# A change to a kernel

A Trainium2 kernel in raw Bass. Each change is traced through the code before it is run; then its result is given, and at the end why.

## The inputs

The reference program's inputs, by name, type and shape:

~~~text
x: float32 [4, 512, 512]
ctx_512: float32 [4, 512, 128]
mask_SxS2_bk1: bool [512, 512]
mask_BxS2_bf0: bool [4, 512]
L0_xattn_Wq: float32 [128, 128]
L0_xattn_bq: float32 [128]
L0_xattn_Wk: float32 [128, 128]
L0_xattn_bk: float32 [128]
L0_ffn_router_w: float32 [512, 8]
L0_ffn_gate_up_w: float32 [8, 512, 512]
L0_ffn_down_w: float32 [8, 256, 512]
L0_ffn_shared_gate_w: float32 [512, 256]
L0_ffn_shared_up_w: float32 [512, 256]
L0_ffn_shared_down_w: float32 [256, 512]
~~~

## The kernel

This version passes the check below. Parts that the changes do not touch are left out, as marked.

~~~python
import numpy as np
import concourse.bass as bass
from concourse import mybir
from contextlib import ExitStack
P = 128
B, S, D, H = 4, 512, 512, 128
T = B * S
TILES = T // P
RT = S // P
KC = D // P
E, K, I = 8, 2, 256
IC = I // P
SHARED = 0
CH = 2
ROUTED = (K * T + E * (P - 1)) // P
JOBS = TILES + ROUTED
EPS = 1e-5
SCALING = float(H) ** -0.5
# ... lines 19 to 23 left out
TS = 3
LAG = 2
AHEAD = 2
ROW = D + E
CHUNKS = 3 * (E + 1)
EARLY = 3 * (E - 1)
NC = K * TILES
CAREFUL = 8
READY = EARLY + 1
FIRST = TILES - LAG
def build(nc, x, ctx, mask, kpad, wq, bq, wk, bk, router_w, gate_up_w, down_w, sg_w, su_w, sd_w, out):
    f32r = mybir.dt.float32r
    f32, bf16, i32, u8 = mybir.dt.float32, mybir.dt.bfloat16, mybir.dt.int32, mybir.dt.uint8
    ALU, ACT, X = mybir.AluOpType, mybir.ActivationFunctionType, mybir.AxisListType.X
# ... lines 38 to 42 left out
    with stack:
        def sem(name):
            return stack.enter_context(nc.semaphore(name))
        def sems(name, n=XS):
            return [sem(f"{name}{i}") for i in range(n)]
        top_of = [(nc.sbuf_base + 31) // 32 * 32]
        size = {f32: 4, f32r: 4, bf16: 2, i32: 4, u8: 1}
        def at(offset, name, shape, dt=f32):
            return nc.alloc_sbuf_tensor_at(name, shape, dt, offset=offset, align_bytes=32)
        def new(name, shape, dt=f32):
            offset = top_of[0]
            top_of[0] = (offset + int(np.prod(shape[1:])) * size[dt] + 31) // 32 * 32
            assert top_of[0] <= nc.sbuf_usable_end
            return at(offset, name, shape, dt)
        def here():
            return top_of[0]
        gu_hi_at = here()
        gu_hi = new("gu_hi", [P, E + 1, KC, 2 * I], f32r)
        dn_hi_at = here()
        dn_hi = new("dn_hi", [P, E + 1, IC, D], f32r)
        gu_lo_at = here()
        gu_lo = new("gu_lo", [P, E + 1, KC, 2 * I], bf16)
        dn_lo_at = here()
        dn_lo = new("dn_lo", [P, E + 1, IC, D], bf16)
        ctx_in = at(gu_hi_at + 6 * 8192, "ctx_in", [P, TILES, H])
        qkT = at(gu_hi_at + 7 * 8192, "qkT", [P, 2 * T])
        ctxT = at(dn_hi_at + 6 * 4096, "ctxT", [P, 2, S])
        mask_pen = at(dn_hi_at + 7 * 4096, "mask_pen", [P, RT, S], bf16)
        kpad_pen = at(dn_hi_at + 8 * 4096, "kpad_pen", [P, B, S], bf16)
        mask_in = at(gu_lo_at + 6 * 4096, "mask_in", [P, RT, S], u8)
        kpad_in = at(gu_lo_at + 6 * 4096 + 2048, "kpad_in", [P, B, S], u8)
        xn = at(gu_lo_at + 7 * 4096, "xn", [P, XS, D])
        wqk = at(dn_lo_at + 6 * 2048, "wqk", [P, 2, H])
        wqkT = at(dn_lo_at + 6 * 2048 + 1024, "wqkT", [P, 2, H])
        pen = at(dn_lo_at + 7 * 2048, "pen", [P, XS, S], bf16)
        x_hi_at = here()
        x_hi = new("x_hi", [P, TS, KC, P], f32r)
        x_lo_at = here()
# ... lines 81 to 83 left out
        h = new("h", [P, 2, I])
        h_hi = new("h_hi", [P, 2, IC, P], f32r)
        h_lo = new("h_lo", [P, 2, IC, P], f32r)
        h_bf = new("h_bf", [P, 2, IC, P], bf16)
# ... lines 88 to 93 left out
        y = at(x2_at, "y", [P, XS, D])
        xg = at(xin_at, "xg", [P, XS, ROW])
        arena = [x2_at + XS * D * 4]
        def old(name, shape, dt=f32):
            offset = arena[0]
            arena[0] = (offset + int(np.prod(shape[1:])) * size[dt] + 31) // 32 * 32
            assert arena[0] <= xin_at + XS * D * 4
            return at(offset, name, shape, dt)
        oh = old("oh", [P, K, TILES * E])
        eq_at = arena[0]
        eq = old("eq", [P, TILES, E])
        lgs = old("lgs", [P, TILES, E])
        both = at(eq_at, "both", [P, K, TILES * E])
        both2_at = arena[0]
        both2 = old("both2", [P, K, TILES * E])
        amap = at(both2_at, "amap", [P, 2, ROUTED])
        tok = at(both2_at + 320, "tok", [P, ROUTED])
        hole = at(both2_at + 480, "hole", [P, ROUTED])
        place = old("place", [P, TILES, E])
# ... lines 113 to 121 stand in the diff
        iotap = new("iotap", [P, P], bf16)
        idx8 = new("idx8", [P, E])
        k128 = new("k128", [P, TILES])
        jcol = new("jcol", [P, ROUTED])
        jlow = new("jlow", [P, CAREFUL], i32)
        tok1 = new("tok1", [P, 1])
        pidx = new("pidx", [P, ROUTED + 1])
        turns16 = new("turns16", [P, ROUTED + 1])
        jexpert = new("jexpert", [P, ROUTED], i32)
        jgather = new("jgather", [P, ROUTED], i32)
        jscatter = new("jscatter", [P, ROUTED], i32)
        jneed = new("jneed", [P, XS - 1, ROUTED], i32)
        efl = new("efl", [P, ROUTED])
        ohs = at(x_bf_at + 1024, "ohs", [P, (TILES + 2) * E], bf16)
        p8 = at(x_bf_at + 1024 + 288, "p8", [P, TILES, E])
        top = new("top", [P, K, TILES])
        best = new("best", [P, TILES])
        pexp = new("pexp", [P, TILES, E])
        slot = new("slot", [P, NC], i32)
        job = new("job", [P, NC], i32)
        row = new("row", [P, NC], i32)
# ... lines 143 to 149 stand in the diff
        rw_lo = new("rw_lo", [P, KC, E], bf16)
        bqk = new("bqk", [P, 2])
        mhalf = new("mhalf", [P, 2])
        bn = new("bn", [P, XS, 2, 6])
        mv = new("mv", [P, XS, 2, 2])
        ve = new("ve", [P, XS, 2])
        rstd = new("rstd", [P, XS, 2])
        nmr = new("nmr", [P, XS])
        rowmax = new("rowmax", [P, XS])
        nbias = new("nbias", [P, XS])
        rowsum = new("rowsum", [P, XS])
        rinv = new("rinv", [P, XS])
        spent = new("spent", [P, 1])
        zeros = at(x2_at + (X2S - 1) * D * 4, "zeros", [P, D])
        qT = qkT[:, 0:T]
        kT = qkT[:, T:2 * T]
# ... lines 166 to 172 stand in the diff
        ps_logit = bank[7][:, 0:TILES * E]
        ps_rank = bank[7][:, TILES * E:(2 * TILES + 1) * E]
        ps_map = bank[7][:, (2 * TILES + 1) * E:(2 * TILES + 1) * E + 2 * ROUTED]
        def ps_g(n):
# ... lines 177 to 182 stand in the diff
        ld_w, ld_b, ld_ctx0, ld_ctx, ld_mask, ld_rw = (
            sem("ld_w"), sem("ld_b"), sem("ld_ctx0"), sem("ld_ctx"), sem("ld_mask"), sem("ld_rw"))
        ld_x, ld_st, st_xn, st_y = sems("ld_x"), sems("ld_st", 3), sems("st_xn"), sems("st_y", X2S)
        gt_xg, add_y = sems("gt_xg"), sems("add_y")
        st_trash, st_p8 = sem("st_trash"), sem("st_p8")
        c_ident, c_half, c_table, zero_s = sem("c_ident"), sem("c_half"), sem("c_table"), sem("zero_s")
        hi_s, lo_s, rwhi_s, rwlo_s = sem("hi_s"), sem("lo_s"), sem("rwhi_s"), sem("rwlo_s")
        bq_ready, wT_ps, wT_ready, ctxT_ps, ctxT_ready, proj_ps, proj_ready = (
            sem("bq_ready"), sem("wT_ps"), sem("wT_ready"), sem("ctxT_ps"), sem("ctxT_ready"), sem("proj_ps"),
            sem("proj_ready"))
        pen_ready, pen_s = sem("pen_ready"), sem("pen_s")
        score_ps, raw_s, max_s, nbias_s, exp_s, rinv_s, x2_s = (
            sem("score_ps"), sem("raw_s"), sem("max_s"), sem("nbias_s"), sem("exp_s"), sem("rinv_s"), sem("x2_s"))
        bn1_s, bn2_s, mv1_s, mv2_s, ve_s, rstd_s, nmr_s, xn_s = (
            sem("bn1_s"), sem("bn2_s"), sem("mv1_s"), sem("mv2_s"), sem("ve_s"), sem("rstd_s"), sem("nmr_s"), sem("xn_s"))
        xT_ps, xhi_s, xbf_s, xlo_s, logit_ps = (
            sem("xT_ps"), sem("xhi_s"), sem("xbf_s"), sem("xlo_s"), sem("logit_ps"))
# ... lines 200 to 207 stand in the diff
        gu_src = gate_up_w.rearrange("e (k p) f -> e p k f", p=P)
        dn_src = down_w.rearrange("e (k p) d -> e p k d", p=P)
        def third(pair, c):
            place, i = c // 3, c % 3
            return pair[0][:, place, CH * i:CH * (i + 1), :] if i < 2 else pair[1][:, place]
        def chunks(s):
            return range(2 * s, 2 * s + 2) if s < 6 else range(s + 6, s + 7) if s < TILES - 1 else range(0)
        def stored_xn(t):
            return 16 * (t // XS + 1)
        def stored_y(t):
            return 16 * (t // X2S + 1)
        @block.sync
        def _(sp):
# ... lines 221 to 228 left out
            for i in range(2):
                for half, w in enumerate((sg_w, su_w)):
                    sp.dma_start(stage[:, i, :, half * I:(half + 1) * I],
# ... lines 232 to 260 left out
            sp.wait_ge(p8_s, 2)
            sp.dma_start(xn_dram.rearrange("(t p) d -> p t d", p=P)[:, :, D:ROW], p8[:]).then_inc(st_p8, 16)
            for t in range(FIRST - 2, TILES):
                y_store(t)
            for c in range(EARLY + 4, CHUNKS):
                weights(c)
        @block.gpsimd
        def _(pool):
            steps = [0]
            def then(ins):
                steps[0] += 1
                ins.then_inc(pool_step, 1)
                pool.wait_ge(pool_step, steps[0])
            g = nc.gpsimd
            def iota(dst, pattern, base_, mult):
                return g.iota(dst, pattern=pattern, base=base_, channel_multiplier=mult,
                              allow_small_or_imprecise_dtypes=True)
            then(g.memset(ident[:], 0.0))
            g.affine_select(out=ident[:], in_=ident[:], compare_op=ALU.not_equal, fill=1.0, base=0,
# ... lines 280 to 282 left out
            def inv_std(r, first, end, number):
                g.tensor_scalar(ve[:, r, first:end], mv[:, r, first:end, 1], EPS, None, ALU.add).then_inc(ve_s, 1)
# ... lines 285 to 289 left out
            def pair_inv_std(s):
# ... lines 291 to 295 left out
                if s < TILES - 1:
                    g.tensor_scalar(nmr[:, s % XS:s % XS + 1], mv[:, s % XS, 0, 0:1], rstd[:, s % XS, 0:1], -1.0,
                                    ALU.mult, ALU.mult).then_inc(nmr_s, 1)
            def penalty(t):
                if t >= XS:
                    pool.wait_ge(max_s, t - XS + 1)
                g.tensor_tensor(pen[:, t % XS, :], mask_pen[:, t % RT, :], kpad_pen[:, t // RT, :],
                                ALU.add).then_inc(pen_s, 1)
# ... lines 304 to 314 left out
            g.dma_start(out_t[TILES:TILES + XS].rearrange("r p d -> p r d"),
                        zeros[:].unsqueeze(1).to_broadcast([P, XS, D])).then_inc(st_trash, 16)
# ... lines 317 to 325 left out
            for s in range(TILES):
# ... lines 327 to 332 left out
                pair_inv_std(s)
                for c in chunks(s)[1:]:
                    low_part(c)
                if s == 4:
                    iota(idx8[:], [[-1, E]], E, 0)
                    iota(k128[:], [[P, TILES]], 0, 0)
                    iota(iotap[:], [[1, P]], 0, 0)
                if s == 5:
                    iota(jcol[:], [[1, ROUTED]], 0, 0)
                    iota(jcolb[:], [[1, ROUTED]], 0, 0)
                    iota(tok1[:], [[0, 1]], 1, 1)
# ... lines 344 to 351 stand in the diff
                    g.affine_select(out=triangle[:], in_=triangle[:], compare_op=ALU.is_gt, fill=0.0, base=0,
                                    pattern=[[1, P]], channel_multiplier=-1).then_inc(c_table, 1)
            pool.wait_ge(pexp_s, TILES)
            g.tensor_scalar(p8[:], pexp[:], BIG, 1.0, ALU.min, ALU.add).then_inc(p8_s, 1)
            def gather(n):
                r = n % XS
                if n < TILES + XS:
                    pool.wait_ge(table_s, 1)
                else:
                    pool.wait_ge(h_s, n - XS + 1)
                g.indirect_dma_start(
# ... lines 363 to 365 left out
            def needed(n, d):
                return pool.value_load(jneed[0:1, d - 1, n - TILES:n - TILES + 1], min_val=16,
                                       max_val=16 * (ROUTED // XS + 1))
            def scatter(n):
# ... lines 370 to 373 left out
                for d in range(1, XS):
                    if not first:
                        pool.wait_ge(add_y[(n - d) % XS], need[d - 1])
                    elif n - d >= TILES:
                        pool.wait_ge(add_y[(n - d) % XS], 16 * ((n - d - TILES) // XS + 1))
                g.indirect_dma_start(
                    out=out, out_offset=bass.IndirectOffsetOnAxis(ap=jscatter[:, n - TILES:n - TILES + 1], axis=0),
                    in_=y[:, r, :], in_offset=None, bounds_check=T + XS * P - 1, compute_op=ALU.add).then_inc(add_y[r], 16)
# ... lines 382 to 391 left out
            pool.wait_ge(scatter_s, 1)
            pool.wait_ge(need_s, XS - 1)
            for n in range(TILES, JOBS):
                if n + XS < JOBS:
# ... lines 396 to 399 left out
            for n in range(JOBS - XS, JOBS):
                pool.wait_ge(add_y[n % XS], 16 * ((n - TILES) // XS + 1))
        @block.scalar
        def _(act):
# ... lines 404 to 410 left out
            def ctx_copy(b):
# ... lines 412 to 414 left out
                a.copy(ctxT[:, b % 2, :], ps_ctxT[:]).then_inc(ctxT_ready, 1)
# ... lines 416 to 424 left out
            def high_part(c):
                act.wait_ge(ld_st[c % 3], 16 * (c // 3 + (2 if c % 3 < 2 else 1)))
                a.copy(third((gu_hi, dn_hi), c), stage[:, c % 3]).then_inc(hi_s, 1)
            def half_tanh(n):
                act.wait_ge(g_ps, n + 1)
                if n >= 2:
                    act.wait_ge(hT_ps, n - 1)
                a.activation(h[:, n % 2, :], ps_g(n)[:, 0:I], ACT.Tanh, scale=0.5).then_inc(act_s, 1)
            def x_high(n):
                act.wait_ge(xT_ps, n + 1)
                if n >= TS:
                    act.wait_ge(g_ps, n - TS + 1)
                    act.wait_ge(logit_ps, min(n - TS + 1, TILES))
                a.copy(x_hi[:, n % TS], rows_T(n)).then_inc(xhi_s, 1)
                a.copy(x_bf[:, n % TS], rows_T(n)).then_inc(xbf_s, 1)
            def h_high(n):
# ... lines 441 to 447 stand in the diff
                act.wait_ge(logit_ps, t + 1)
                a.activation(pexp[:, t, :], ps_logit[:, E * t:E * (t + 1)], ACT.Exp, scale=-1.0).then_inc(pexp_s, 1)
            def normal(s):
                act.wait_ge(nmr_s, s + 1)
                if s >= XS:
                    act.wait_ge(st_xn[s % XS], stored_xn(s - XS))
                    act.wait_ge(xT_ps, s - XS + 1)
                a.activation(xn[:, s % XS, :], x2[:, s % X2S, :], ACT.Identity, bias=nmr[:, s % XS:s % XS + 1],
                             scale=rstd[:, s % XS, 0:1]).then_inc(xn_s, 1)
            act.wait_ge(wT_ps, 1)
            a.copy(wqkT[:].rearrange("p w o -> p (w o)"), ps_wT[:, 0:2 * H]).then_inc(wT_ready, 1)
            ctx_copy(0)
            act.wait_ge(ld_b, 32)
            a.mul(bqk[:, 0:1], bqk[:, 0:1], SCALING).then_inc(bq_ready, 1)
# ... lines 462 to 465 left out
            a.copy(rw_hi[:], rw[:]).then_inc(rwhi_s, 1)
            def late_high(c):
                if c % 3 < 2:
                    act.wait_ge(score_ps, TILES)
# ... lines 470 to 472 left out
            for s in range(TILES):
# ... lines 474 to 485 left out
                if s >= 1:
                    x_high(s - 1)
                if s < TILES - 1:
                    if j >= 0:
                        h_high(j)
                        chosen_exp(j)
                    if s == TILES - 2:
                        late_high(EARLY)
            chosen_exp(FIRST - 1)
            h_high(FIRST - 1)
            x_high(TILES - 1)
            chosen_exp(TILES - 2)
            late_high(EARLY + 1)
            late_high(EARLY + 2)
# ... lines 500 to 512 stand in the diff
            act.wait_ge(map_ps, 4)
            a.copy(amap[:].rearrange("p a j -> p (a j)"), ps_map).then_inc(map_s, 1)
            def silu(n):
                e = act.value_load(jexpert[0:1, n - TILES:n - TILES + 1], min_val=1, max_val=E)
                act.wait_ge(g_ps, n + 1)
                act.wait_ge(hT_ps, n - 1)
                a.activation(h[:, n % 2, :], ps_g(n)[:, 0:I], ACT.Silu,
                             scale=xg[:, n % XS, bass.ds(e + (D - 1), 1)]).then_inc(act_s, 1)
# ... lines 521 to 532 stand in the diff
            h_high(JOBS - 1)
        @block.vector
        def _(dve):
            v = nc.vector
            def x_stats(t):
                r = (t - AHEAD) % XS
                dve.wait_ge(ld_x[t % XS], 16 * (t // XS + 1))
                v.bn_stats(bn[:, r, 1, :], xin[:, t % XS, :]).then_inc(bn1_s, 1)
            def x_mean(t):
                r = (t - AHEAD) % XS
                dve.wait_ge(bn1_s, t + 1)
                v.bn_aggr(mv[:, r, 1, :], bn[:, r, 1, :]).then_inc(mv1_s, 1)
# ... lines 545 to 550 left out
            def raw_scores(t):
                dve.wait_ge(score_ps, t + 1)
                dve.wait_ge(mv1_s, t + 1)
                v.scalar_tensor_tensor(ps_score[t % 2][:], xin[:, t % XS, :], mv[:, (t - AHEAD) % XS, 1, 0:1],
                                       ps_score[t % 2][:], ALU.subtract, ALU.mult).then_inc(raw_s, 1)
            def mask_and_max(t):
                dve.wait_ge(raw_s, t + 1)
                dve.wait_ge(pen_s, t + 1)
                v.tensor_tensor_reduce(out=ps_score[t % 2][:], in0=ps_score[t % 2][:], in1=pen[:, t % XS, :], scale=1.0,
                                       scalar=MASKED / 2, op0=ALU.add, op1=ALU.max,
                                       accum_out=rowmax[:, t % XS:t % XS + 1]).then_inc(max_s, 1)
            def neg_max(t):
                dve.wait_ge(max_s, t + 1)
                dve.wait_ge(rstd_s, t + 1)
                v.tensor_scalar(nbias[:, t % XS:t % XS + 1], rowmax[:, t % XS:t % XS + 1],
                                rstd[:, (t - AHEAD) % XS, 1:2], -1.0, ALU.mult, ALU.mult).then_inc(nbias_s, 1)
# ... lines 567 to 569 left out
            def residual(t):
# ... lines 571 to 573 left out
                elif t == X2S - 1:
                    dve.wait_ge(st_trash, 16)
                v.scalar_tensor_tensor(x2[:, t % X2S, :], ps_score[t % 2][:], rinv[:, t % XS:t % XS + 1],
                                       xin[:, t % XS, :], ALU.mult, ALU.add).then_inc(x2_s, 1)
            def x_low(n):
                dve.wait_ge(xbf_s, n + 1)
                if n >= TS:
                    dve.wait_ge(g_ps, n - TS + 1)
                    dve.wait_ge(logit_ps, min(n - TS + 1, TILES))
                v.tensor_tensor(x_lo[:, n % TS], rows_T(n), x_hi[:, n % TS].bitcast(f32), ALU.subtract).then_inc(xlo_s, 1)
            def h_low(n):
# ... lines 585 to 591 stand in the diff
                v.scalar_tensor_tensor(h[:, n % 2, :], h[:, n % 2, :], 1.0, ps_g(n)[:, 0:I], ALU.add,
                                       ALU.mult).then_inc(sm_s, 1)
                dve.wait_ge(sm_s, n + 1)
                v.scalar_tensor_tensor(h[:, n % 2, :], ps_g(n)[:, I:2 * I], 0.5, h[:, n % 2, :], ALU.mult,
                                       ALU.mult).then_inc(h_s, 1)
            def y_shared(n):
                dve.wait_ge(y_ps, n + 1)
                dve.wait_ge(xn_s, n + 1)
                v.tensor_tensor(x2[:, n % X2S, :], ps_y(n)[:], x2[:, n % X2S, :], ALU.add).then_inc(y_s, 1)
            dve.wait_ge(ld_mask, 32)
            v.tensor_scalar(mask_pen[:], mask_in[:], MASKED, None, ALU.mult).then_inc(pen_ready, 1)
            x_stats(0)
            x_mean(0)
            v.tensor_scalar(kpad_pen[:], kpad_in[:], MASKED, None, ALU.mult).then_inc(pen_ready, 1)
# ... lines 606 to 609 left out
            for s in range(TILES):
# ... lines 611 to 616 left out
                if j >= 1:
                    h_low(j - 1)
# ... lines 619 to 627 left out
                if s < TILES - 1:
# ... lines 629 to 632 left out
                    if s >= 1:
                        x_low(s - 1)
            steps = [0]
            def then(ins):
                steps[0] += 1
                ins.then_inc(dve_step, 1)
                dve.wait_ge(dve_step, steps[0])
            def wide(column, shape):
                return column.unsqueeze(2).to_broadcast(shape)
            def fetch(part, first, end):
                dve.wait_ge(logit_ps, end)
                if part == 0:
                    dve.wait_ge(pexp_s, end)
                    dve.wait_ge(st_y[(TILES - X2S) % X2S], stored_y(TILES - X2S))
                else:
                    dve.wait_ge(pexp_s, end - 1)
                    dve.wait_ge(st_y[(TILES - X2S + 1) % X2S], stored_y(TILES - X2S + 1))
                v.tensor_copy(lgs[:, first:end, :].rearrange("p t e -> p (t e)"), ps_logit[:, E * first:E * end]).then_inc(lgs_s, 1)
                dve.wait_ge(lgs_s, part + 1)
            def choose(k, first, end):
                n = end - first
                src = lgs[:, first:end, :]
                ids = idx8[:].unsqueeze(1).to_broadcast([P, n, E])
                chosen = oh[:, k].rearrange("p (t e) -> p t e", e=E)[:, first:end, :]
                then(v.tensor_reduce(top[:, k, first:end], src, X, ALU.max))
                then(v.tensor_tensor(eq[:, first:end, :], src, wide(top[:, k, first:end], [P, n, E]), ALU.is_equal))
                then(v.tensor_tensor(eq[:, first:end, :], eq[:, first:end, :], ids, ALU.mult))
                then(v.tensor_reduce(best[:, first:end], eq[:, first:end, :], X, ALU.max))
                then(v.tensor_tensor(chosen, ids, wide(best[:, first:end], [P, n, E]), ALU.is_equal))
                if k == 0:
                    then(v.scalar_tensor_tensor(src, chosen, -BIG, src, ALU.mult, ALU.add))
            def chosen_sum():
                dve.wait_ge(g_ps, FIRST)
                v.memset(ohs[:, 0:E], 0.0)
                v.memset(ohs[:, (TILES + 1) * E:], 0.0)
                v.tensor_tensor(ohs[:, E:(TILES + 1) * E], oh[:, 0], oh[:, 1], ALU.add).then_inc(ohs_s, 1)
            def last_normal():
                t = TILES - 1
                dve.wait_ge(rstd_s, t + AHEAD + 1)
                dve.wait_ge(st_xn[t % XS], stored_xn(t - XS))
                dve.wait_ge(xT_ps, t - XS + 1)
                v.tensor_scalar(xn[:, t % XS, :], x2[:, t % X2S, :], mv[:, t % XS, 0, 0:1], rstd[:, t % XS, 0:1],
                                ALU.subtract, ALU.mult).then_inc(xn_s, 1)
            def weights_of_choices():
                dve.wait_ge(p8_s, 1)
                v.reciprocal(p8[:], p8[:]).then_inc(p8_s, 1)
# ... lines 679 to 687 stand in the diff
                then(v.tensor_tensor(both2[:], oh[:], place[:].rearrange("p t e -> p (t e)").unsqueeze(1).to_broadcast(
                    [P, K, TILES * E]), ALU.mult))
                with nc.allow_low_precision("whole numbers"):
                    then(v.tensor_reduce(slot[:], both2[:].rearrange("p k (t e) -> p (k t) e", e=E), X, ALU.add))
                v.tensor_scalar(job[:], slot[:], 7, None, ALU.logical_shift_right)
                then(v.tensor_scalar(row[:], slot[:], P - 1, None, ALU.bitwise_and))
# ... lines 694 to 714 stand in the diff
                for d in range(1, XS):
                    then(v.tensor_tensor(other[:, d - 1, d:], efl[:, d:], efl[:, 0:ROUTED - d], ALU.not_equal))
                    v.scalar_tensor_tensor(jneed[:, d - 1, d:], other[:, d - 1, d:], 16.0, turns16[:, 0:ROUTED - d],
                                           ALU.mult, ALU.add).then_inc(need_s, 1)
            def tables():
# ... lines 720 to 733 stand in the diff
            choose(0, FIRST, TILES)
            choose(1, FIRST, TILES)
            chosen_sum()
            weights_of_choices()
            count()
            place_of_choice()
            job_of_choice()
            row_of_choice(0)
# ... lines 742 to 754 stand in the diff
            y_shared(TILES - 1)
            def gated(n):
                e = dve.value_load(jexpert[0:1, n - TILES:n - TILES + 1], min_val=1, max_val=E)
                dve.wait_ge(act_s, n + 1)
                v.scalar_tensor_tensor(h[:, n % 2, :], ps_g(n)[:, I:2 * I], xg[:, n % XS, bass.ds(e + (D - 1), 1)],
                                       h[:, n % 2, :], ALU.mult, ALU.mult).then_inc(h_s, 1)
            def y_routed(n):
                dve.wait_ge(y_ps, n + 1)
                if n < TILES + XS:
                    dve.wait_ge(st_y[n % XS], 16 * ((TILES - 1 - n % XS) // X2S + 1))
                else:
# ... lines 766 to 776 stand in the diff
            h_low(JOBS - 1)
            y_routed(JOBS - 1)
        @block.tensor
        def _(pe):
            tn = nc.tensor
            def ctx_transpose(b):
                pe.wait_ge(ld_ctx if b else ld_ctx0, 16)
                if b:
                    pe.wait_ge(ctxT_ready, b)
                for r in range(RT):
                    last = tn.transpose(ps_ctxT[:, r * P:(r + 1) * P], ctx_in[:, b * RT + r, :], ident[:])
                last.then_inc(ctxT_ps, 1)
            def projections(b):
# ... lines 790 to 792 left out
                for w in range(2):
                    if b:
                        pe.wait_ge(proj_ready, 2 * b - 1 + w)
                    tn.matmul(ps_proj[w][:], wqkT[:, w, :], ctxT[:, b % 2, :], start=True, stop=True).then_inc(proj_ps, 1)
            def scores(t):
# ... lines 798 to 800 left out
                tn.matmul(ps_score[t % 2][:], qT[:, t * P:(t + 1) * P], kT[:, (t // RT) * S:(t // RT + 1) * S], start=True,
                          stop=True).then_inc(score_ps, 1)
            def xn_transpose(t):
# ... lines 804 to 807 left out
                for k in range(KC):
                    last = tn.transpose(ps_xT[0][:, k * P:(k + 1) * P], xn[:, t % XS, k * P:(k + 1) * P], ident[:])
                last.then_inc(xT_ps, 1)
            def logits(t):
                if t == 0:
                    pe.wait_ge(rwlo_s, 1)
                else:
                    pe.wait_ge(pexp_s, t)
# ... lines 816 to 818 left out
                for k in range(KC):
                    tn.matmul(dst, x_bf[:, t % TS, k, :], rw_lo[:, k, :], start=(k == 0), stop=False)
                for k in range(KC):
                    tn.matmul(dst, x_lo[:, t % TS, k, :], rw_hi[:, k, :], start=False, stop=False)
                for k in range(KC):
                    last = tn.matmul(dst, x_hi[:, t % TS, k, :], rw_hi[:, k, :], start=False, stop=(k == KC - 1))
                last.then_inc(logit_ps, 1)
            def gate_up_high(n, e):
# ... lines 827 to 829 left out
                elif n > TILES + 1:
                    pe.wait_ge(h_s, n - 1)
                elif n:
                    pe.wait_ge(h_s, min(n, TILES))
                for k in range(KC):
                    tn.matmul(ps_g(n)[:], x_hi[:, n % TS, k, :], gu_hi[:, e, k, :], start=(k == 0), stop=False)
            def gate_up_low(n, e):
                pe.wait_ge(xbf_s, n + 1)
                for k in range(KC):
                    tn.matmul(ps_g(n)[:], x_bf[:, n % TS, k, :], gu_lo[:, e, k, :], start=False, stop=False)
            def gate_up_rest(n, e):
                pe.wait_ge(xlo_s, n + 1)
                for k in range(KC):
                    last = tn.matmul(ps_g(n)[:], x_lo[:, n % TS, k, :], gu_hi[:, e, k, :], start=False, stop=(k == KC - 1))
# ... lines 844 to 854 stand in the diff
                if n == FIRST - 1:
                    pe.wait_ge(x2_s, TILES)
                elif n >= FIRST:
                    pe.wait_ge(y_s, n - 1)
                elif n:
                    pe.wait_ge(y_s, n)
                for c in range(IC):
                    tn.matmul(ps_y(n)[:], h_hi[:, n % 2, c, :], dn_hi[:, e, c, :], start=(c == 0), stop=False)
                pe.wait_ge(hbf_s, n + 1)
                for c in range(IC):
                    tn.matmul(ps_y(n)[:], h_bf[:, n % 2, c, :], dn_lo[:, e, c, :], start=False, stop=False)
                pe.wait_ge(hlo_s, n + 1)
                for c in range(IC):
                    last = tn.matmul(ps_y(n)[:], h_lo[:, n % 2, c, :], dn_hi[:, e, c, :], start=False, stop=(c == IC - 1))
                last.then_inc(y_ps, 1)
            def ranks():
                pe.wait_ge(ohs_s, 1)
                pe.wait_ge(c_table, 1)
                tn.matmul(ps_rank, ones[:], ohs[:, 0:(TILES + 1) * E], start=True, stop=False)
                for d in range(2, TILES + 1):
                    tn.matmul(ps_rank[:, d * E:], ones[:], ohs[:, E:(TILES + 2 - d) * E], start=False, stop=False)
                last = tn.matmul(ps_rank, triangle[:], ohs[:, E:], start=False, stop=True)
                last.then_inc(rank_ps, 1)
            def job_rows(part):
# ... lines 879 to 885 stand in the diff
                for _ in range(count):
                    tn.transpose(bank[2][:, 0:P], ident[:], ident[:])
            pe.wait_ge(c_ident, 1)
            pe.wait_ge(ld_w, 32)
            for w in range(2):
                last = tn.transpose(ps_wT[:, w * H:(w + 1) * H], wqk[:, w, :], ident[:])
            last.then_inc(wT_ps, 1)
            ctx_transpose(0)
            projections(0)
            ctx_transpose(1)
            scores(0)
            for s in range(TILES):
# ... lines 898 to 904 left out
                if j >= 0:
                    gate_up_high(j, SHARED)
                    gate_up_low(j, SHARED)
                    gate_up_rest(j, SHARED)
                if j >= 1:
                    down(j - 1, SHARED)
# ... lines 911 to 913 left out
                    scores(s + 1)
                if 0 <= j < FIRST - 1:
                    h_transpose(j)
                    logits(j)
            logits(FIRST - 1)
            h_transpose(FIRST - 1)
            gate_up_high(TILES - 2, SHARED)
            xn_transpose(TILES - 1)
            pe.wait_ge(lgs_s, 1)
            logits(TILES - 2)
            gate_up_low(TILES - 2, SHARED)
# ... lines 925 to 945 stand in the diff
                if n > TILES + 1:
                    pe.wait_ge(xbf_s, n - 1)
                    pe.wait_ge(xlo_s, n - 1)
                elif n == TILES:
                    pe.wait_ge(xbf_s, TILES)
                    pe.wait_ge(xlo_s, TILES)
# ... lines 952 to 973 stand in the diff
                before = e
            h_transpose(JOBS - 1)
            down(JOBS - 1, before)
_INS = ['x', 'ctx_512', 'mask_SxS2_bk1', 'mask_BxS2_bf0', 'L0_xattn_Wq', 'L0_xattn_bq', 'L0_xattn_Wk',
        'L0_xattn_bk', 'L0_ffn_router_w', 'L0_ffn_gate_up_w', 'L0_ffn_down_w', 'L0_ffn_shared_gate_w',
        'L0_ffn_shared_up_w', 'L0_ffn_shared_down_w']
def kernel(**inputs):
    import concourse.bacc as _bacc
    from concourse.bass_utils import run_bass_kernel_spmd as _run
    nc = _bacc.Bacc("TRN2", target_bir_lowering=False, num_devices=1, dynamic_dma_scratch_size=SCRATCH)
    arrays, args = {}, []
# ... lines 985 to 992 left out
~~~

## The check

Each version is built for the chip and then run in the instruction-level simulator with its race detector on. The run must end, and the outputs must be finite and agree with the reference within bounds. A version can fail by a data race, a semaphore race, a deadlock, NaN or inf, wrong values, a read of memory that it has not written, or a refusal by the build. The simulator fills memory that was never written with NaN and refuses most reads of bytes that still belong to an earlier tile. The race detector takes semaphore waits and drains, with what follows from them, as order. Queue order serves between TensorE's matmuls and transposes, except in the row-tile case below; on another engine it does not order a compute instruction's write after an earlier compute instruction's read, whatever the distance. It also counts as data races, when nothing orders them, two engines on one PSUM bank and 32-partition quadrant, reads included; two matmuls from different row tiles of one tiling mode into one bank and quadrant; and two Pool instructions in which different Q7 cores both read or both write the same 16 partitions, the cores being counted from each operand's start partition. A wait on an engine's compute instruction covers its earlier compute instructions. Most reads of SBUF or PSUM bytes last written under another tensor's name are refused, padding included.

## Change 1, to the kernel above

~~~diff
--- before.py
+++ after.py
@@ -113,9 +113,11 @@
         other = at(arena[0], "other", [P, XS - 1, ROUTED])
         cmp = old("cmp", [P, E, TILES])
         ecmp = old("ecmp", [P, ROUTED, E], bf16)
-        G = old("G", [P, NC, ROUTED], bf16)
-        R = old("R", [P, NC, 2, ROUTED], bf16)
-        OB = [at(x_hi_at + 2048, "OB0", [P, NC // 4, P], bf16), at(x_lo_at + 2048, "OB1", [P, NC // 4, P], bf16)]
+        G = old("G", [P, ROUTED, NC], bf16)
+        R = old("R", [P, 2, ROUTED, NC], bf16)
+        OB = [at(x_hi_at + 2048, "OB0", [P, P, NC // 4], bf16), at(x_lo_at + 2048, "OB1", [P, P, NC // 4], bf16)]
+        rows_wide = at(gu_hi_at + 8 * 8192, "rows_wide", [P, P, NC // 4], bf16)
+        jobs_wide = at(gu_hi_at + 8 * 8192 + 2048, "jobs_wide", [P, ROUTED, NC], bf16)
         ident = new("ident", [P, P])
         ones = new("ones", [P, P], bf16)
         triangle = new("triangle", [P, P], bf16)
@@ -143,7 +145,8 @@
         rowf = new("rowf", [P, NC], bf16)
         jobf = new("jobf", [P, NC], bf16)
         jcolb = new("jcolb", [P, ROUTED], bf16)
-        ntile = [new(f"ntile{i}", [P, 4 + E]) for i in range(4)]
+        ntile = new("ntile", [P, 4 + E])
+        ends = new("ends", [P, E])
         base = new("base", [P, E])
         rw = new("rw", [P, KC, E])
         rw_hi = new("rw_hi", [P, KC, E], f32r)
@@ -166,7 +169,6 @@
         bank = [stack.enter_context(nc.psum_tensor(f"bank{i}", [P, 512], f32)) for i in range(8)]
         ps_score = bank[0:2]
         ps_xT = bank[2:4]
-        ps_hT = bank[5]
         ps_wT = bank[3]
         ps_ctxT = bank[4]
         ps_proj = bank[5:7]
@@ -177,6 +179,8 @@
             return bank[0] if n >= TILES - 1 and n % 2 else bank[4]
         def ps_y(n):
             return bank[1] if n >= FIRST - 1 and n % 2 else bank[6]
+        def ps_hT(n):
+            return bank[7] if n == TILES - 1 else bank[5]
         def rows_T(n):
             src = ps_xT[n % 2 if n >= TILES else 0]
             return src[:].rearrange("p (k t) -> p k t", k=KC)
@@ -200,8 +204,8 @@
         g_ps, act_s, sm_s, h_s, hT_ps, hhi_s, hbf_s, hlo_s, y_ps, y_s = (
             sem("g_ps"), sem("act_s"), sem("sm_s"), sem("h_s"), sem("hT_ps"), sem("hhi_s"), sem("hbf_s"), sem("hlo_s"),
             sem("y_ps"), sem("y_s"))
-        lgs_s, pexp_s, p8_s, ohs_s, rank_ps, G_s, R0_s, R1_s, OB_s, map_ps, map_s, expert_s, row_s, table_s, scatter_s, need_s = (
-            sem("lgs_s"), sem("pexp_s"), sem("p8_s"), sem("ohs_s"), sem("rank_ps"), sem("G_s"), sem("R0_s"), sem("R1_s"),
+        lgs_s, wide_s, pexp_s, p8_s, ohs_s, rank_ps, G_s, R0_s, R1_s, OB_s, map_ps, map_s, expert_s, row_s, table_s, scatter_s, need_s = (
+            sem("lgs_s"), sem("wide_s"), sem("pexp_s"), sem("p8_s"), sem("ohs_s"), sem("rank_ps"), sem("G_s"), sem("R0_s"), sem("R1_s"),
             sem("OB_s"), sem("map_ps"), sem("map_s"), sem("expert_s"), sem("row_s"), sem("table_s"), sem("scatter_s"), sem("need_s"))
         pool_step, dve_step = sem("pool_step"), sem("dve_step")
         block = stack.enter_context(nc.Block())
@@ -344,8 +348,7 @@
                 if s == 6:
                     iota(turns16[:], [[16, (ROUTED + 1) // XS], [0, XS]], 0, 0)
                     iota(pidx[:], [[0, (ROUTED + 1) // XS], [P, XS]], T + 1, 1)
-                    for i in range(4):
-                        g.memset(ntile[i][:], 0.0)
+                    g.memset(ntile[:], 0.0)
                 if s == 7:
                     g.memset(ones[:], 1.0)
                     then(g.memset(triangle[:], 1.0))
@@ -441,7 +444,7 @@
                 act.wait_ge(hT_ps, n + 1)
                 if n >= 2:
                     act.wait_ge(y_ps, n - 1)
-                bank_ = ps_hT[:, 0:I].rearrange("p (c t) -> p c t", c=IC)
+                bank_ = ps_hT(n)[:, 0:I].rearrange("p (c t) -> p c t", c=IC)
                 a.copy(h_hi[:, n % 2], bank_).then_inc(hhi_s, 1)
                 a.copy(h_bf[:, n % 2], bank_).then_inc(hbf_s, 1)
             def chosen_exp(t):
@@ -500,13 +503,16 @@
             act.wait_ge(lgs_s, 2)
             chosen_exp(TILES - 1)
             half_tanh(TILES - 2)
+            act.wait_ge(score_ps, TILES)
+            a.copy(jobs_wide[:], jcolb[:].unsqueeze(2).to_broadcast([P, ROUTED, NC])).then_inc(wide_s, 1)
+            a.copy(rows_wide[:], iotap[:].unsqueeze(2).to_broadcast([P, P, NC // 4])).then_inc(wide_s, 1)
             half_tanh(TILES - 1)
             act.wait_ge(c_half, 1)
             a.activation(spent[:], mhalf[:, 0:1], ACT.Silu)
             act.wait_ge(G_s, 1)
             for t in range(TILES):
-                last = a.mul(R[:].rearrange("p (k t) m j -> p k t m j", k=K)[:, :, t, 1, :],
-                             G[:].rearrange("p (k t) j -> p k t j", k=K)[:, :, t, :], float(P * t))
+                last = a.mul(R[:, 1].rearrange("p j (k t) -> p j k t", k=K)[:, :, :, t],
+                             G[:].rearrange("p j (k t) -> p j k t", k=K)[:, :, :, t], float(P * t))
                 if t % (TILES // 2) == TILES // 2 - 1:
                     last.then_inc(R0_s, 1)
             late_high(EARLY + 3)
@@ -521,12 +527,13 @@
             h_high(TILES - 2)
             h_high(TILES - 1)
             x_high(TILES)
+            x_high(TILES + 1)
             act.wait_ge(expert_s, 1)
             for n in range(TILES, JOBS):
                 if n > TILES:
                     h_high(n - 1)
                 silu(n)
-                if n + 1 < JOBS:
+                if TILES < n < JOBS - 1:
                     x_high(n + 1)
                 if n in (TILES + 1, TILES + 2):
                     late_high(EARLY + 4 + n - TILES - 1)
@@ -585,7 +592,7 @@
                 dve.wait_ge(hbf_s, n + 1)
                 if n >= 2:
                     dve.wait_ge(y_ps, n - 1)
-                v.tensor_tensor(h_lo[:, n % 2], ps_hT[:, 0:I].rearrange("p (c t) -> p c t", c=IC),
+                v.tensor_tensor(h_lo[:, n % 2], ps_hT(n)[:, 0:I].rearrange("p (c t) -> p c t", c=IC),
                                 h_hi[:, n % 2].bitcast(f32), ALU.subtract).then_inc(hlo_s, 1)
             def gated_shared(n):
                 dve.wait_ge(act_s, n + 1)
@@ -679,9 +686,8 @@
             def count():
                 dve.wait_ge(rank_ps, 1)
                 then(v.tensor_tensor(cmp[:], wide(ps_rank[:, TILES * E:], [P, E, TILES]), k128[:].unsqueeze(1).to_broadcast([P, E, TILES]), ALU.is_gt))
-                then(v.tensor_reduce(ntile[0][:, 4:], cmp[:], X, ALU.add))
-                then(v.tensor_tensor_scan(base[:], ones[:, 0:E], ntile[0][:, 3:3 + E], 0.0, ALU.mult, ALU.add))
-                then(v.tensor_tensor(ntile[3][:, 4:], base[:], ntile[0][:, 4:], ALU.add))
+                then(v.tensor_reduce(ntile[:, 4:], cmp[:], X, ALU.add))
+                then(v.tensor_tensor_scan(base[:], ones[:, 0:E], ntile[:, 3:3 + E], 0.0, ALU.mult, ALU.add))
                 then(v.scalar_tensor_tensor(place[:], base[:].unsqueeze(1).to_broadcast([P, TILES, E]), float(P),
                                             ps_rank[:, 0:TILES * E].rearrange("p (t e) -> p t e", e=E), ALU.mult, ALU.add))
             def place_of_choice():
@@ -694,21 +700,24 @@
                 then(v.tensor_copy(jobf[:], job[:]))
                 v.tensor_copy(rowf[:], row[:]).then_inc(row_s, 1)
             def job_of_choice():
-                v.tensor_tensor(G[:], wide(jobf[:], [P, NC, ROUTED]), jcolb[:].unsqueeze(1).to_broadcast([P, NC, ROUTED]),
+                dve.wait_ge(wide_s, 2)
+                v.tensor_tensor(G[:], jobs_wide[:], jobf[:].unsqueeze(1).to_broadcast([P, ROUTED, NC]),
                                 ALU.is_equal).then_inc(G_s, 1)
                 dve.wait_ge(G_s, 1)
-                v.tensor_scalar(R[:, :, 0, :], G[:], tok1[:], None, ALU.mult).then_inc(R1_s, 1)
+                v.tensor_scalar(R[:, 0], G[:], tok1[:], None, ALU.mult).then_inc(R1_s, 1)
             def row_of_choice(part):
                 n = NC // 4
                 if part >= 2:
                     dve.wait_ge(map_ps, part - 1)
                 dve.wait_ge(row_s, 1)
-                v.tensor_tensor(OB[part % 2][:], iotap[:].unsqueeze(1).to_broadcast([P, n, P]),
-                                wide(rowf[:, part * n:(part + 1) * n], [P, n, P]), ALU.is_equal).then_inc(OB_s, 1)
+                v.tensor_tensor(OB[part % 2][:], rows_wide[:], rowf[:, part * n:(part + 1) * n].unsqueeze(1).to_broadcast(
+                    [P, P, n]), ALU.is_equal).then_inc(OB_s, 1)
+            def jobs_of_experts():
+                then(v.tensor_tensor(ends[:], base[:], ntile[:, 4:], ALU.add))
+                then(v.tensor_tensor(ecmp[:], wide(jcol[:], [P, ROUTED, E]),
+                                     ends[:].unsqueeze(1).to_broadcast([P, ROUTED, E]), ALU.is_ge))
+                then(v.tensor_reduce(efl[:], ecmp[:], X, ALU.add))
             def job_experts():
-                then(v.tensor_tensor(ecmp[:], wide(jcol[:], [P, ROUTED, E]),
-                                     ntile[3][:, 4:].unsqueeze(1).to_broadcast([P, ROUTED, E]), ALU.is_ge))
-                then(v.tensor_reduce(efl[:], ecmp[:], X, ALU.add))
                 then(v.tensor_scalar(jexpert[:], efl[:], float(E - 1), 1.0, ALU.min, ALU.add))
                 v.tensor_scalar(jlow[:], jexpert[:, 0:CAREFUL], 3.0, 3.0, ALU.mult, ALU.add).then_inc(expert_s, 1)
             def scatter_waits():
@@ -720,14 +729,14 @@
                 dve.wait_ge(map_s, 1)
                 then(v.tensor_tensor(tok[:], amap[:, 0], amap[:, 1], ALU.add))
                 v.tensor_scalar(jgather[:], tok[:], -1.0, 0.0, ALU.add, ALU.max).then_inc(table_s, 1)
+            def scatter_rows():
                 then(v.tensor_scalar(hole[:], tok[:], 0.0, None, ALU.is_equal))
                 then(v.tensor_tensor(hole[:], hole[:], pidx[:, 0:ROUTED], ALU.mult))
                 v.scalar_tensor_tensor(jscatter[:], tok[:], -1.0, hole[:], ALU.add, ALU.add).then_inc(scatter_s, 1)
+            last_normal()
             fetch(0, 0, FIRST)
             x_low(TILES - 2)
-            last_normal()
             choose(0, 0, FIRST)
-            h_low(FIRST - 1)
             x_low(TILES - 1)
             choose(1, 0, FIRST)
             fetch(1, FIRST, TILES)
@@ -742,13 +751,16 @@
             row_of_choice(1)
             row_of_choice(2)
             row_of_choice(3)
+            jobs_of_experts()
+            tables()
+            h_low(FIRST - 1)
             job_experts()
-            tables()
+            scatter_rows()
             gated_shared(TILES - 2)
             gated_shared(TILES - 1)
             y_shared(FIRST - 2)
+            scatter_waits()
             h_low(TILES - 2)
-            scatter_waits()
             y_shared(FIRST - 1)
             h_low(TILES - 1)
             y_shared(TILES - 2)
@@ -766,11 +778,12 @@
                     dve.wait_ge(add_y[n % XS], 16 * ((n - TILES) // XS))
                 v.tensor_copy(y[:, n % XS, :], ps_y(n)[:]).then_inc(y_s, 1)
             x_low(TILES)
+            x_low(TILES + 1)
             for n in range(TILES, JOBS):
                 if n > TILES:
                     h_low(n - 1)
                 gated(n)
-                if n + 1 < JOBS:
+                if TILES < n < JOBS - 1:
                     x_low(n + 1)
                 if n > TILES:
                     y_routed(n - 1)
@@ -844,11 +857,14 @@
                 last.then_inc(g_ps, 1)
             def h_transpose(n):
                 pe.wait_ge(h_s, n + 1)
-                if n:
+                if n == TILES:
+                    pe.wait_ge(hlo_s, n - 1)
+                    pe.wait_ge(hbf_s, n - 1)
+                elif n and n != TILES - 1:
                     pe.wait_ge(hlo_s, n)
                     pe.wait_ge(hbf_s, n)
                 for c in range(IC):
-                    last = tn.transpose(ps_hT[:, c * P:(c + 1) * P], h[:, n % 2, c * P:(c + 1) * P], ident[:])
+                    last = tn.transpose(ps_hT(n)[:, c * P:(c + 1) * P], h[:, n % 2, c * P:(c + 1) * P], ident[:])
                 last.then_inc(hT_ps, 1)
             def down(n, e):
                 pe.wait_ge(hhi_s, n + 1)
@@ -879,7 +895,7 @@
                 n = NC // 4
                 pe.wait_ge(OB_s, part + 1)
                 for i in range(part * n, (part + 1) * n):
-                    last = tn.matmul(ps_map, OB[part % 2][:, i - part * n, :], R[:, i].rearrange("p m j -> p (m j)"),
+                    last = tn.matmul(ps_map, OB[part % 2][:, :, i - part * n], R[:, :, :, i].rearrange("p m j -> p (m j)"),
                                      start=(i == 0), stop=(i == NC - 1))
                 last.then_inc(map_ps, 1)
             def keep_busy(count):
@@ -925,21 +941,22 @@
             logits(TILES - 1)
             gate_up_rest(TILES - 2, SHARED)
             gate_up_high(TILES - 1, SHARED)
-            down(FIRST - 1, SHARED)
             pe.wait_ge(pexp_s, TILES)
             ranks()
             gate_up_low(TILES - 1, SHARED)
             gate_up_rest(TILES - 1, SHARED)
-            keep_busy(28)
+            keep_busy(24)
             pe.wait_ge(R1_s, 1)
             for part in range(4):
                 pe.wait_ge(R0_s, min(part + 1, 2))
                 job_rows(part)
                 keep_busy(4)
-            keep_busy(6)
+            keep_busy(4)
+            down(FIRST - 1, SHARED)
             h_transpose(TILES - 2)
+            pe.wait_ge(map_s, 1)
+            h_transpose(TILES - 1)
             down(TILES - 2, SHARED)
-            h_transpose(TILES - 1)
             down(TILES - 1, SHARED)
             def x_transpose(n):
                 pe.wait_ge(gt_xg[n % XS], 16 * ((n - TILES) // XS + 1))
@@ -952,22 +969,31 @@
                 for k in range(KC):
                     last = tn.transpose(ps_xT[n % 2][:, k * P:(k + 1) * P], xg[:, n % XS, k * P:(k + 1) * P], ident[:])
                 last.then_inc(xT_ps, 1)
+            def expert_of(n):
+                return pe.value_load(jexpert[0:1, n - TILES:n - TILES + 1], min_val=0, max_val=E)
+            def low_of(n):
+                return pe.value_load(jlow[0:1, n - TILES:n - TILES + 1], min_val=6, max_val=CHUNKS)
             pe.wait_ge(expert_s, 1)
+            e, low = expert_of(TILES), low_of(TILES)
             x_transpose(TILES)
             before = None
             for n in range(TILES, JOBS):
-                e = pe.value_load(jexpert[0:1, n - TILES:n - TILES + 1], min_val=0, max_val=E)
+                if n > TILES:
+                    e = expert_of(n)
+                if TILES < n < TILES + CAREFUL:
+                    low = low_of(n)
                 if n < TILES + CAREFUL:
-                    low = pe.value_load(jlow[0:1, n - TILES:n - TILES + 1], min_val=6, max_val=CHUNKS)
                     pe.wait_ge(lo_s, low)
                 else:
                     pe.wait_ge(lo_s, CHUNKS)
                 gate_up_high(n, e)
-                if n > TILES:
+                if n == TILES:
+                    x_transpose(n + 1)
+                else:
                     h_transpose(n - 1)
                 gate_up_low(n, e)
                 gate_up_rest(n, e)
-                if n + 1 < JOBS:
+                if TILES < n < JOBS - 1:
                     x_transpose(n + 1)
                 if n > TILES:
                     down(n - 1, before)
~~~

### Trace

1. Hunks in diff order.
- G, R and OB are transposed so the choice index is innermost. `rows_wide` and `jobs_wide` are new at `gu_hi_at + 8 * 8192`.
- `ntile` becomes one tensor, and `ends` is new.
- `ps_hT(n)` is bank 7 for n = 15, else bank 5.
- Semaphore `wide_s` is new.
- Pool: one memset of `ntile`.
- Scalar: `h_high` uses `ps_hT(n)`; two broadcast copies increment `wide_s`; the R muls are re-indexed; `x_high(TILES + 1)` moves forward.
- Vector: `h_low` uses `ps_hT(n)`; `count`, `job_of_choice` and `row_of_choice` use the new layouts; `jobs_of_experts` and `scatter_rows` are split off; `last_normal` moves first, `h_low(FIRST - 1)` moves after `tables`, `scatter_waits` moves up, `x_low(TILES + 1)` moves forward.
- Tensor: new waits in `h_transpose`, strided operands in `job_rows`, `down(FIRST - 1)` after the job rows, `h_transpose(TILES - 1)` before `down(TILES - 2)`, an early `x_transpose(17)`, and register loads regrouped.

2. Sizes. K = 2 and TILES = 16, so NC = 32 and NC // 4 = 8. ROUTED = (4096 + 1016) // 128 = 39. G is 39·32·2 = 2496 bytes and R 4992 bytes, both unchanged. Each OB is 128·8·2 = 2048 bytes, also unchanged. Three `ntile` tensors go and one 32-byte `ends` comes, so space shrinks. `rows_wide` takes bytes 0 to 2048 of place 8 in `gu_hi`, and `jobs_wide` takes 2048 to 4544. A place is 4·512·4 = 8192 bytes, so both fit in it.

3. Who held place 8 before? `qkT` starts at place 7 and is 4096·4 = 16384 bytes, so kT is exactly place 8. The last reader is `scores(15)`. ScalarE runs `act.wait_ge(score_ps, TILES)` before both copies. That closes the overlap with kT. The sources `iotap` and `jcolb` come from Pool at s = 4 and 5, and ScalarE later waits for `nmr_s` up to 15 in `normal`, which covers them.

4. The first reads of the wide tensors. `job_of_choice` has `dve.wait_ge(wide_s, 2)` before G is formed, and all `row_of_choice` calls follow it on VectorE. Every byte read was written under its own name at that point. Write to first read is ordered.

5. Who writes place 8 next? `third` gives `place, i = c // 3, c % 3`. For c = 24: place 8, i = 0, destination `gu_hi[:, 8, 0:2, :]`, 2·512·4 = 4096 bytes from the start of place 8. That covers all of `rows_wide` and 2048 of `jobs_wide`'s 2496 bytes. EARLY = 21, so c = 24 is `late_high(EARLY + 3)`, on ScalarE directly after the R muls. Is every read of the wide tensors finished by then?

6. `jobs_wide` has one reader, the G instruction, which increments `G_s`. ScalarE has `act.wait_ge(G_s, 1)` ahead of the muls, so this half closes.

7. `rows_wide` has four readers, parts 0 to 3, each incrementing `OB_s`.
- ScalarE has no printed wait on `OB_s`. Its `act.wait_ge(map_ps, 4)` stands after `late_high(EARLY + 3)`, so it cannot protect this write.
- Part 3 on VectorE waits `map_ps >= 2`. That comes from `job_rows(1)`, before which TensorE waits `R0_s >= min(2, 2) = 2`.
- `R0_s` reaches 2 only with the mul at t = 15, the last one before `late_high(24)`.
- So part 3 always starts after the last mul completes, when ScalarE is already free to begin the overwriting copy. TensorE's 8 matmuls lie between that mul and the read; only the stage wait and an already met `score_ps` wait lie between it and the copy.

8. Could the stage wait order it? `high_part(24)` waits `ld_st[0]` to reach 16·(8 + 2) = 160. The load's issue is in left-out lines. It must not depend on anything behind `map_ps = 4` at ScalarE, or ScalarE would hang. VectorE's signals after part 3 come through `tables`, which waits `map_s`, itself behind this copy. `OB_s` is otherwise waited only by `job_rows`. The rest of `late_high` is also left out; an `OB_s` wait of 4 common to all its calls would hang, since `late_high(21)` runs before `G_s`. The printed lines therefore leave ScalarE's write and VectorE's read unordered.

9. The remaining places. `OB[...][:, :, i]` steps 8 elements within a partition, and `R[:, :, :, i]` merges (2, 39) to 78 elements of step 32 because 39·32 is the outer step. TensorE takes partitions from dim 0 only, so both are legal. Column m·39 + j keeps its old position in `ps_map`.

10. `ntile[:, 3:11]` reads the zeroed column 3 and the counts 0 to 6, so `base` is as before. `ends` is `base` plus the counts, formed after `base` and before `ecmp`, each step waited through `then`.

11. Bank 7 for `h_transpose(15)`. TensorE first waits `map_s`, which ends ScalarE's read of `ps_map`. VectorE's logit and rank reads precede `gated_shared(15)`, covered by `h_s >= 16`. `h_transpose(16)` writes bank 5 and waits `hlo_s` and `hbf_s` at 15, the readers of transpose 14. No bank conflict.

12. Is there a cycle from delaying `down(13)` and `h_low(13)`? TensorE runs all `job_rows` before `down(13)`. VectorE's `tables` needs `map_s`, which needs `map_ps = 4`, which needs no `h_low(13)`. Then `h_low(13)`, `gated_shared(14)` and `h_transpose(14)` follow. `y_shared(12)` needs the earlier `down(12)`. No cycle.

13. The early `x_transpose(17)` writes bank 3, whose old user is the initial weight transpose. `x_high(17)` and `x_low(17)` write slot 2 after `g_ps >= 15`, the end of tile 14's reads. ScalarE reaches `silu(16)` after `x_high(17)`, and TensorE issues that transpose before needing `h_s` of 16. OB0 occupies `x_hi` slot 1, reused by tile 16 after `map_ps = 4`. This holds.

14. Weighing. The only fault found is `late_high(24)` overwriting `rows_wide` with no wait on part 3's read. It holds on every schedule, because the ordering is missing rather than lost by timing. If the copy lands wholly first, the same read would also meet bytes written under `gu_hi`'s name. Nothing orders the two, so the race detector is the likelier first report. The forecast is a data race on place 8 of `gu_hi`.

Verdict before the run: it fails with a data race (chance of passing: 7 in 100).

### Result

The version failed with a data race.

~~~text
RaceCondition: Single-core race (core 0)
WRITE(gu_hi_49) without proper synchronization with prior op READ(rows_wide_93) which is DVE instruction #275, but this WRITE is only synchronized with DVE instructions through #272.
Prior Instruction I-3945 : DVE TensorTensor wait:S[row_s]>=1 out=[dt.bfloat16@OB1_92_set:[[1024, 128], [1, 1024]]] in=[dt.bfloat16@rows_wide_93_set:[[1024, 128], [1, 1024]], dt.bfloat16@rowf_119_set+8:[[32, 128], [0, 128], [1, 8]]] op=AluOpType.is_equal  update:S[OB_s]++1
Current Instruction I-2243 : ACT TensorCopy wait:S[ld_st0]>=160 out=[dt.float32r@gu_hi_49_set+16384:[[18432, 128], [1, 1024]]] in=[dt.float32@stage_71_set:[[3072, 128], [1, 1024]]]  update:S[hi_s]++1
~~~

## Trying a fix

Steps 7 and 8 found this. I-2243 is `late_high(EARLY + 3)`, and I-3945 is part 3's OB1 write, DVE #275; ACT is ordered only through #272. ScalarE needs `OB_s` at 4 before the copy. The call site suffices, as the other readers and places hold.

~~~diff
--- before.py
+++ after.py
@@ -516,4 +516,5 @@
                 if t % (TILES // 2) == TILES // 2 - 1:
                     last.then_inc(R0_s, 1)
+            act.wait_ge(OB_s, 4)
             late_high(EARLY + 3)
             act.wait_ge(map_ps, 4)
~~~

`OB_s` rises once for each of the four `row_of_choice` calls, so 4 covers every read of `rows_wide`. Part 3 needs `map_ps` at 2, which needs the R muls already issued above the new wait and not chunk 24, so no cycle forms. Chunk 25 comes later on the same engine and is covered too. The remaining risk is a second fault in the reordered tail or in left-out lines; the printed waits there hold, so passing is likely. Chance of passing: 85 in 100.

The patched version passed the check.

The run confirms that `act.wait_ge(OB_s, 4)` ends the race and deadlocks nothing; the version was not run on a chip. It cures the fault and keeps the whole change, giving up any overlap of chunk 24's copy with parts 0 to 3. The printed places show nothing else to mend. The cause calls I-3945 "part 3's OB1 write"; `rowf_119_set+8` is `part * n` = 8, so it is part 1.

## Why change 1 failed

The message and the check give the rule: a write after another engine's read needs a semaphore path. Before the change `row_of_choice` read `iotap` directly, a tensor with its own space that no weight chunk fills, so no such wait was needed.

A chip is exposed too: the Trainium skill's architecture page calls unsynchronised concurrent access a real hazard. Part 3 starts only after the last mul, just when the copy may run (not run).

The trace in hindsight. Steps 5 to 8 decided it. One sentence of step 8 is too broad: VectorE's signals after part 3 do not all come through `tables`, since `jobs_of_experts` increments `dve_step` before it. Only VectorE's own printed waits use `dve_step`, so the conclusion stands. The trace argued from part 3, while the message names part 1, which has no `map_ps` wait; both reads lack the same order. Step 8 had left open whether a left-out wait guards the copy: the result settles that none does. The trace named no second fault, and the patched version's pass shows none.

To carry over. When a scratch tensor is laid over a region that later loads fill, work out which chunk writes those exact bytes and check that its engine waits, directly or through a chain of waits, for the last reader of each tensor there, since a wait that covers one scratch tensor may leave its neighbour open.
